# A change to a kernel

A Trainium2 kernel in raw Bass. Each change is traced through the code before it is run; then its result is given, and at the end why.

## The inputs

From the reference program:

~~~python
kernel_name = 'mk_xattn_seq_d2_seqx_r4_8b08bb'
~~~

The reference program's inputs, by name, type and shape:

~~~text
x: float32 [8, 112, 512]
ctx_2048: float32 [8, 375, 512]
mask_BxS2_bf1: bool [8, 375]
L0_xattn_ln1_w: float32 [512]
L0_xattn_ln1_b: float32 [512]
L0_xattn_q_w: float32 [512, 512]
L0_xattn_q_b: float32 [512]
L0_xattn_k_w: float32 [512, 512]
L0_xattn_k_b: float32 [512]
L0_xattn_v_w: float32 [512, 512]
L0_xattn_v_b: float32 [512]
L0_xattn_cproj_w: float32 [512, 512]
L0_xattn_cproj_b: float32 [512]
L0_xattn_ln2_w: float32 [512]
L0_xattn_ln2_b: float32 [512]
L0_xattn_fc_w: float32 [512, 2048]
L0_xattn_fc_b: float32 [2048]
L0_xattn_proj_w: float32 [2048, 512]
L0_xattn_proj_b: float32 [512]
L1_xattn_ln1_scale: float32 [512]
L1_xattn_ln1_offset: float32 [512]
L1_xattn_wq1: float32 [512, 2048]
L1_xattn_bq1: float32 [2048]
L1_xattn_wk1: float32 [512, 2048]
L1_xattn_bk1: float32 [2048]
L1_xattn_wv1: float32 [512, 2048]
L1_xattn_bv1: float32 [2048]
L1_xattn_wo1: float32 [2048, 512]
L1_xattn_bo1: float32 [512]
L1_xattn_bias_k1: float32 [1, 1, 16, 128]
L1_xattn_bias_v1: float32 [1, 1, 16, 128]
L1_xattn_ln2_scale: float32 [512]
L1_xattn_ln2_offset: float32 [512]
L1_xattn_wq2: float32 [512, 2048]
L1_xattn_bq2: float32 [2048]
L1_xattn_wk2: float32 [512, 2048]
L1_xattn_bk2: float32 [2048]
L1_xattn_wv2: float32 [512, 2048]
L1_xattn_bv2: float32 [2048]
L1_xattn_wo2: float32 [2048, 512]
L1_xattn_bo2: float32 [512]
L1_xattn_bias_k2: float32 [1, 1, 16, 128]
L1_xattn_bias_v2: float32 [1, 1, 16, 128]
L1_xattn_ln_mlp_scale: float32 [512]
L1_xattn_ln_mlp_offset: float32 [512]
L1_xattn_w_fc1: float32 [512, 2048]
L1_xattn_b_fc1: float32 [2048]
L1_xattn_w_fc2: float32 [2048, 512]
L1_xattn_b_fc2: float32 [512]
~~~

## The kernel

This version passes the check below. Parts that the changes do not touch are left out, as marked.

~~~python
from contextlib import ExitStack
import concourse.bass as bass
from concourse import mybir
F32 = mybir.dt.float32
F32R = mybir.dt.float32r
U8 = mybir.dt.uint8
ACT = mybir.ActivationFunctionType
ALU = mybir.AluOpType
AX_X = mybir.AxisListType.X
ds = bass.ds
P = 128
NB = 8
LQ = 112
LK = 375
KW = LK + 1
D = 512
DT = D // P
ROWS = NB * LQ
RT = ROWS // P
HALF = ROWS // 2
# ... lines 21 to 26 stand in the diff
EPS = 1e-5
LARGEST = 3.4028234663852886e38
A_Q0, A_K0, A_M0 = 0, 1, 2
# ... lines 30 to 36 left out
OUT_CHUNKS = [(0, 3), (3, 3), (6, 2)]
CHUNK_FREE = [-(-(b0 + nb) * LQ // P) for b0, nb in OUT_CHUNKS]
CHUNK_OF = [min(c for c, (b0, nb) in enumerate(OUT_CHUNKS) if (r + 1) * P <= (b0 + nb) * LQ) for r in range(RT)]
# ... lines 40 to 66 left out
class Place:
    def __init__(self, att, a, group, pair, parity, final=False):
        self.att, self.a, self.group, self.pair, self.parity = att, a, group, pair, parity
        self.b = 2 * pair + parity
        self.swap = isinstance(self.b, int) and self.b == NB - 1
        self.final_pair = final
        self.final = final and self.swap
        self.head = all(isinstance(i, int) and i == 0 for i in (group, pair))
        blocks = a * GROUPS + group
        self.batch = att.batch0 + blocks * NB + self.b
        self.same_parity = att.batch0 // 2 + blocks * PAIRS + pair
        self.block = blocks
        self.tile = self.batch * NT
# ... lines 80 to 85 stand in the diff
    def next(self):
        if self.swap:
            return Place(self.att, self.a, self.group + 1, 0, 0)
        if self.parity:
            return Place(self.att, self.a, self.group, self.pair + 1, 0, self.final_pair)
        return Place(self.att, self.a, self.group, self.pair, 1, self.final_pair)
    def before(self):
        if self.parity:
            return Place(self.att, self.a, self.group, self.pair, 0, self.final_pair)
        if self.head:
            return None
        if isinstance(self.pair, int) and self.pair == 0:
# ... lines 98 to 109 left out
    def split_own(self, t):
        return {2: (0, 1), 3: (2, 3)}.get(t, ()) if self.att.layer and self.loads else ()
# ... lines 112 to 119 left out
def wait(eng, sem, value):
    if isinstance(value, int) and value <= 0:
        return
    eng.wait_ge(sem, value)
def build(nc, x_in, ctx_in, kd_in_all, mask_in, blocks_a, blocks_b, vec_a, vec_b, value_rows, value_bias_rows, row_bias, eye, out):
    q_scr = nc.dram_tensor("q_scratch", [GROUPS, NB, P, NT * LQ], F32).ap()
    o_scr = nc.dram_tensor("o_scratch", [GROUPS, NB, P, NT * LQ], F32).ap()
    ctx_scr = nc.dram_tensor("context_halves", [NB, 2, P, DT * KW], F32).ap()
    kd_scr = nc.dram_tensor("context_by_key_halves", [NB, 2, P, 3 * D], F32).ap()
    pex_scr = nc.dram_tensor("extra_probability", [2 * GROUPS, NB, NT * LQ], F32).ap()
    with ExitStack() as ctx:
        def sb(name, shape, dt=F32):
# ... lines 132 to 160 stand in the diff
        pt = [[sb(f"pt{i}_{h}", [P, 3, NT * LQ], F32R) for h in ("hi", "lo")] for i in range(2)]
        extra_p = sb("extra_p", [LQ, 2 * NT])
# ... lines 163 to 169 stand in the diff
        eps_column, std, rstd = (row_columns[:, i * RT:(i + 1) * RT] for i in range(3))
        max_neg, prob_sum, prob_rcp = (row_columns[:, 3 * RT + 4 * i:3 * RT + 4 * i + 4] for i in range(3))
        def bank(name):
            return ctx.enter_context(nc.psum_tensor(name, [P, 512], F32))
# ... lines 174 to 178 left out
        ps_c = [ps_v, ps_o[1]]
        ps_s0, ps_t0, ps_o0 = [*ps_s, ps_t[1], ps_o[1]], ps_t[0], ps_o[0]
        vecs_in, mask_in_sem = sem("vecs_in"), sem("mask_in")
        x_in_sem = [sem(f"x_in{i}") for i in range(2)]
        ctx_in_sem = [sem(f"ctx_in{i}") for i in range(2)]
        vec_t, vec_ev, vec_split, xv_diff = (sem(n) for n in ("vec_t", "vec_ev", "vec_split", "xv_diff"))
        cleared = sem("cleared")
        w_in = [sem(f"w_in_{s}") for s in "ab"]
        w_hi = [sem(f"w_hi_{s}") for s in "ab"]
        w_lo = [sem(f"w_lo_{s}") for s in "ab"]
        ln_stat, ln_agg, ln_std, ln_rstd, ln_xhat, ln_turn, ln_act, ln_hi, ln_lo = (
            sem("ln_" + n) for n in ("stat", "agg", "std", "rstd", "xhat", "turn", "act", "hi", "lo"))
        bias_in, bias_add = sem("bias_in"), sem("bias_add")
        q_mm, q_act, q_hi, q_lo = (sem("q_" + n) for n in ("mm", "act", "hi", "lo"))
        q_out = [sem(f"q_out{i}") for i in range(4)]
        q_in = [sem(f"q_in{i}") for i in range(2)]
        cs_hi, cs_lo = sem("cs_hi"), sem("cs_lo")
        k_mm, k_hi, k_lo, k_extra = sem("k_mm"), sem("k_hi"), sem("k_lo"), sem("k_extra")
        v_mm, v_ev = sem("v_mm"), sem("v_ev")
        ctx_out, kd_in, kd_out, ct_in, ck_in, extra_out = (
            [sem(f"{n}{i}") for i in range(2)] for n in ("ctx_out", "kd_in", "kd_out", "ct_in", "ck_in", "extra_out"))
        kd_hi, kd_lo = sem("kd_hi"), sem("kd_lo")
        t_lo, c_mm, c_hi, c_lo = sem("t_lo"), sem("c_mm"), sem("c_hi"), sem("c_lo")
        early_hi, early_lo = sem("early_hi"), sem("early_lo")
        extra_ev, extra_in, z_term, z_mm, z_ev, z_out = (
            sem(n) for n in ("extra_ev", "extra_in", "z_term", "z_mm", "z_ev", "z_out"))
        s_mm, s_max, s_exp, s_rcp, s_norm = (sem("s_" + n) for n in ("mm", "max", "exp", "rcp", "norm"))
        key_masked = sem("key_masked")
        t_mm, t_ev, av_mm = sem("t_mm"), sem("t_ev"), sem("av_mm")
        o_ev, o_lo = sem("o_ev"), sem("o_lo")
        p_in = [sem(f"p_in{i}") for i in range(len(OUT_CHUNKS))]
        p_hi, p_lo = sem("p_hi"), sem("p_lo")
        y_mm, x_add = sem("y_mm"), sem("x_add")
        h_mm, h_act, h_hi, h_lo = (sem("h_" + n) for n in ("mm", "act", "hi", "lo"))
        stored = sem("stored")
        act_waited, dve_waited, pool_waited, sp_waited = (sem(n + "_waited") for n in ("act", "dve", "pool", "sp"))
        block = ctx.enter_context(nc.Block())
# ... lines 216 to 247 left out
        def pair_of(att, a, group, p, one_batch, final=False):
# ... lines 249 to 256 left out
        def batches(eng, a, prologue, one_batch, epilogue):
            def block(group, final=False):
# ... lines 259 to 265 left out
            for group in range(1, GROUPS - 1):
                block(group)
            block(GROUPS - 1, True)
            epilogue(Place(ATT1, a, GROUPS - 1, PAIRS - 1, 1, True))
        def fill(place, t, j):
            kind, *part = (FILL_FIRST if place.head and place.parity == 0 else FILL)[t][j]
# ... lines 272 to 274 left out
            return (None, None) if place.final else (VALUE, (place.next(), *part))
        def turn_bank(place, j):
            return ps_v if place.final and j % 2 else ps_t0
# ... lines 278 to 294 stand in the diff
            return ps_s[0] if place.final and t % 2 else ps_o[0]
        def hidden_place(c, f, half):
            n = MLP_CHUNKS[c][1]
# ... lines 298 to 318 left out
        def split_place(part, c):
            b0, nb = OUT_CHUNKS[c]
# ... lines 321 to 344 left out
        def cols(att):
            return col_b if att.layer else col_a
        @block.sync
        def _(sp):
            def load_block(slot, n, columns=range(NT)):
                if not exists(slot, n):
                    return
                src = (blocks_a, blocks_b)[slot][ds(n, 1)].rearrange("o p (k n) -> (o p) k n", k=DT)
# ... lines 353 to 370 left out
            def store_context(place):
                sp.wait_ge(cs_lo, DT * place.batch + DT)
                sp.sem_inc(sp_waited, 1)
                for s in range(2):
                    dst = ctx_scr[ds(place.b, 1), s].rearrange("o p f -> (o p) f")
                    sp.dma_start(dst, cs[place.parity][s][:, 0:DT * KW].bitcast(F32)).then_inc(ctx_out[place.parity], 16)
            def load_halves(place):
                for s in range(2):
                    src = ctx_scr[ds(place.b, 1), s].rearrange("o p f -> (o p) f")
                    sp.dma_start(cs[place.parity][s][:, 0:DT * KW].bitcast(F32), src).then_inc(ct_in[place.parity], 16)
            def load_by_key(place):
                for s in range(2):
                    src = kd_scr[ds(place.b, 1), s].rearrange("o p f -> (o p) f")
# ... lines 384 to 397 left out
            def query(layer, a, group, slot, n, step, norm=None, between=None):
                for i in range(2 * NT):
# ... lines 400 to 402 left out
                    dst = q_scr[ds(group, 1), half * 4:half * 4 + 4, :, t * LQ:(t + 1) * LQ]
# ... lines 404 to 415 left out
            def load_q(place):
                wait(sp, s_mm, place.att.units_before(place.tile - NT))
                src = q_scr[ds(place.group, 1), ds(place.b, 1)].rearrange("g b p f -> (g b p) f")
                sp.dma_start(q[place.parity][1].bitcast(F32), src).then_inc(q_in[place.parity], 16)
            def attend_first():
                def prologue(place):
                    for i in range(4):
                        sp.wait_ge(q_out[i], 32)
                    sp.sem_inc(sp_waited, 1)
                def one_batch(place):
                    if not place.final:
# ... lines 427 to 431 left out
                        load_block(1, 1)
                    if place.swap:
                        load_block(0, place.block_a + 2)
# ... lines 435 to 441 stand in the diff
                    src = o_scr[group, b0:b0 + nb].rearrange("b p f -> p b f")
# ... lines 443 to 453 stand in the diff
                    dst = pex_scr[ds(place.block, 1), ds(place.b, 1)].rearrange("o b (r t) -> r (o b t)", t=NT)
                    sp.dma_start(dst, extra_p[:, NT * place.parity:NT * place.parity + NT]).then_inc(extra_out[place.parity], 16)
                def load_extra(place):
# ... lines 457 to 467 stand in the diff
                    sp.sem_inc(sp_waited, 1)
                def prologue(place):
                    def between(i):
# ... lines 471 to 477 left out
                    sp.sem_inc(sp_waited, 1)
                def one_batch(place):
                    if place.after(2):
# ... lines 481 to 490 stand in the diff
                        sp.sem_inc(sp_waited, 1)
                        load_by_key(place.next())
                    if place.after(2):
                        load_q(place.after(2))
                    if place.loads:
                        load_block(1, place.block_b + 1)
                        load_block(0, place.block_a + 1)
                def epilogue(place):
                    sp.wait_ge(k_mm, place.tile + NT)
# ... lines 500 to 506 stand in the diff
                    src = kd_in_all[ds(2 * fg + parity, 1)].rearrange("o p f -> (o p) f")
                    sp.dma_start(ctx_raw[parity][:], src).then_inc(kd_in[parity], 16)
            def project(layer, a, group, slot, n, step, x0, norm=None):
                if layer == 0:
                    sp.wait_ge(cs_lo, DT * NB)
                    load_by_key_raw(0)
                if layer and group + 1 < GROUPS:
# ... lines 514 to 516 left out
                if layer and group + 1 < GROUPS:
                    load_block(slot, n + 2)
            def mlp(m, fg, e, x0, norm=None, before=None):
                na, nb = mlp_block(m, fg)
                if m == 0:
                    for parity in range(2):
                        sp.wait_ge(kd_lo, 6 * fg + 3 * parity + 3)
                        sp.sem_inc(sp_waited, 1)
                        for s in range(2):
                            dst = kd_scr[ds(2 * fg + parity, 1), s].rearrange("o p f -> (o p) f")
                            sp.dma_start(dst, ckd[parity][s][:].bitcast(F32)).then_inc(kd_out[parity], 16)
# ... lines 528 to 542 left out
            def load_x(i):
                r0, r1 = X_PARTS[i]
                src = x_in[r0 * P:r1 * P, :].rearrange("(r p) d -> p r d", p=P)
                sp.dma_start(x[:, r0:r1, :], src).then_inc(x_in_sem[i], 16)
            def load_first_block(slot):
                src = (blocks_a, blocks_b)[slot][0].rearrange("p (k n) -> p k n", k=DT)
# ... lines 549 to 627 left out
        def _(act):
            def split_hi(slot, n, subs, free):
                if not exists(slot, n) or not subs:
                    return
                act.wait_ge(w_in[slot], 16 * NT * (n + 1))
                for s in subs:
                    if free:
                        act.wait_ge(*free(s))
                    act.activation(w[slot][0][:, :, s * P:(s + 1) * P], w_raw[slot][:, :, s * P:(s + 1) * P],
                                   ACT.Identity).then_inc(w_hi[slot], 1)
# ... lines 638 to 750 left out
            def attend(a):
                def key_hi(place, t):
                    tile = place.tile + t
                    act.wait_ge(k_mm, tile + 1)
                    wait(act, s_mm, ATT1.units_before(tile - 1))
                    act.sem_inc(act_waited, 1)
                    act.activation(k[t % 2][0][:, 0:LK], ps_k[:, 0:LK], ACT.Identity,
                                   bias=col_b[:, ds(place.column((C_BK0, C_BK1), t), 1)]).then_inc(k_hi, 1)
                def turned(place, t):
                    act.wait_ge(t_mm, place.unit + t + 1)
                    if t == 0 and not place.head:
                        act.wait_ge(c_mm, NT * place.visit - NT)
                    act.activation(turned_place(0, place, t), ps_t[t % 2][:, 0:3 * LQ].rearrange("p (i r) -> p i r", i=3),
# ... lines 764 to 781 stand in the diff
                    buf = t % 2
                    act.wait_ge(s_max, place.unit + t + 1)
                    wait(act, t_mm, place.unit + t - 1)
                    act.activation(prob[buf][0:LQ, 0:KW], ps_s[buf][0:LQ, 0:KW], ACT.Exp,
                                   bias=max_neg[0:LQ, buf:buf + 1],
                                   accum_out=prob_sum[0:LQ, buf:buf + 1]).then_inc(s_exp, 1)
                def prologue(place):
# ... lines 789 to 802 left out
                    for i in range(2):
                        act.wait_ge(q_out[i], 16 * stores_before(i, 1, a, GROUPS - 1))
                    act.sem_inc(act_waited, 1)
                    last_query(query, a, between)
# ... lines 807 to 831 stand in the diff
                    act.wait_ge(c_mm, NT * place.visit)
                    act.activation(first_outputs_early(early[0]), landing(0).rearrange("p (b t r) -> p b t r", t=NT, r=LQ),
                                   ACT.Identity).then_inc(early_hi, 1)
                    for d in range(1, DT):
# ... lines 836 to 842 stand in the diff
                for c in range(len(OUT_CHUNKS)):
                    act.wait_ge(p_in[c], 16 * (GROUPS * a + group + 1))
                    act.wait_ge(*free[min(c, len(free) - 1)])
                    act.activation(chunk_place(0, group, c), landed_chunk(group, c), ACT.Identity).then_inc(p_hi, 1)
            def project(layer, a, group, slot, n, step, x0, norm=None):
                if layer and group + 1 < GROUPS:
                    outputs_hi(a, group + 1, *((y_mm, x0 + free) for free in CHUNK_FREE))
                if layer and group + 1 < GROUPS:
                    split_hi(slot, n + 1, range(4), lambda s: (y_mm, x0 + RT))
# ... lines 852 to 855 left out
            def mlp(m, fg, e, x0, norm=None, before=None):
                na, nb = mlp_block(m, fg)
                def by_key_hi(fg, part):
                    parity, cols = part // 3, slice(part % 3 * D, (part % 3 + 1) * D)
                    if part % 3 == 0:
                        act.wait_ge(kd_in[parity], 16 * fg + 16)
                        wait(act, kd_out[parity], 32 * fg)
                    act.activation(ckd[parity][0][:, cols], ctx_raw[parity][:, cols], ACT.Identity).then_inc(kd_hi, 1)
                for c, (r0, nr) in enumerate(MLP_CHUNKS):
                    for f in range(4):
# ... lines 866 to 868 left out
                        wait(act, h_lo, u - 1)
                        act.sem_inc(act_waited, 1)
# ... lines 871 to 898 left out
        def _(dve):
# ... lines 900 to 984 left out
            def attend_first():
# ... lines 986 to 1021 left out
                def one_batch(place):
                    for t in range(NT):
                        following = place.key(t + 1)
                        for j in range(SUB0):
# ... lines 1026 to 1032 left out
                            if (t, j) == (2, 0) and place.after(2):
                                wait(dve, k_mm, place.after(2).tile - NT)
                                dve.wait_ge(ctx_out[place.parity], 32 * place.pairs + 32)
# ... lines 1036 to 1044 left out
            def attend(a):
                def key_lo(place, t):
                    dve.wait_ge(k_hi, place.tile + t + 1)
                    dve.scalar_tensor_tensor(out=k[t % 2][1][:, 0:LK], in0=ps_k[:, 0:LK],
                                             scalar=col_b[:, ds(place.column((C_BK0, C_BK1), t), 1)],
                                             in1=k[t % 2][0][:, 0:LK], op0=ALU.add, op1=ALU.subtract).then_inc(k_lo, 1)
# ... lines 1051 to 1054 left out
                def normalized_1(place, t):
                    buf, col = t % 2, NT * place.parity + t
                    def extra_probability():
                        if t == 0 and not place.head:
                            dve.wait_ge(extra_out[place.parity], 16 * place.pairs)
                        dve.tensor_scalar(extra_p[:, col:col + 1], prob[buf][0:LQ, LK:KW], prob_rcp[0:LQ, buf:buf + 1], None,
                                          ALU.mult).then_inc(extra_ev, 1)
                    normalize(place.unit + t, prob[buf], buf, extra_probability)
                def turned_lo(place, t):
                    dve.wait_ge(t_ev, place.unit + t + 1)
# ... lines 1065 to 1084 stand in the diff
                            split_q(place)
                            key_lo(place, 0)
                            key_lo(place, 1)
# ... lines 1088 to 1094 left out
                        if t == 3:
                            turned_lo(place, 0)
                    last_query(query, a, between)
# ... lines 1098 to 1108 stand in the diff
                            turned_lo(*place.key(t + 1))
# ... lines 1110 to 1117 stand in the diff
                            split_q(place.next())
                def epilogue(place):
                    for d in range(DT):
# ... lines 1121 to 1126 left out
                    for t in range(NT):
                        output(place, t)
# ... lines 1129 to 1131 left out
            def outputs_lo(a, group, c):
                dve.wait_ge(p_hi, 3 * (GROUPS * a + group) + c + 1)
                dve.tensor_tensor(chunk_place(1, group, c), landed_chunk(group, c), chunk_place(0, group, c),
                                  ALU.subtract).then_inc(p_lo, 1)
            def add_y(r, e, x0):
                dve.wait_ge(y_mm, x0 + r + 1)
                dve.wait_ge(bias_add, RT * e + r + 1)
                wait(dve, x_add, x0 + r + 1 - RT)
                dve.tensor_tensor(x[:, r, :], ps_y[r % 4][:], x[:, r, :], ALU.add).then_inc(x_add, 1)
# ... lines 1141 to 1167 left out
            def mlp(m, fg, e, x0, norm=None, before=None):
# ... lines 1169 to 1172 left out
                def hidden(c):
                    r0, nr = MLP_CHUNKS[c]
                    wait(dve, y_mm, x0)
                    for f in range(4):
                        u = HIDDEN * (4 * m + fg) + 4 * c + f
                        hi, lo = (hidden_place(c, f, s) for s in range(2))
# ... lines 1179 to 1239 left out
        def _(pe):
            def product(out, stationary, moving, first, last):
                (w_h, w_l), (m_h, m_l) = stationary, moving
                pe.matmul(out, w_h, m_h, start=first, stop=False)
                pe.matmul(out, w_h, m_l, start=False, stop=False)
                return pe.matmul(out, w_l, m_h, start=False, stop=last)
# ... lines 1246 to 1298 left out
            def value(place, i, start=0, end=DT):
# ... lines 1300 to 1305 left out
                for c in range(start, end):
                    last = product(ps_v[0:n, :],
# ... lines 1308 to 1311 left out
            def attend_first():
                def score_quad(place, t):
# ... lines 1314 to 1317 left out
                    for i, (q_s, k_s) in enumerate(((0, 0), (0, 1), (1, 0))):
                        for j in range(SUB0):
                            rows = slice(HD0 * j, HD0 * (j + 1))
                            last = pe.matmul(ps_s0[j][0:LQ, 0:KW], q[place.parity][q_s][rows, t * LQ:(t + 1) * LQ],
# ... lines 1322 to 1324 left out
                def turn(place, t, j):
# ... lines 1326 to 1331 left out
                    for i, n in enumerate(n for _, n in KEY_TILES):
                        last = pe.transpose(turn_bank(place, j)[0:n, i * LQ:(i + 1) * LQ],
                                            prob_0[j][0:LQ, i * P:i * P + n], ident[0:LQ, 0:LQ])
                    last.then_inc(t_mm, 1)
                def weighted(place, t):
# ... lines 1337 to 1340 left out
                    for i, n in enumerate(n for _, n in KEY_TILES):
                        for j in range(SUB0):
                            rows = slice(HD0 * j, HD0 * (j + 1))
                            last = pe.matmul(ps_o0[rows, 0:LQ],
# ... lines 1345 to 1369 left out
            def attend(a):
                def scores(place, t):
# ... lines 1372 to 1376 left out
                    wait(pe, s_exp, unit - 1)
                    product(ps_s[buf][0:LQ, 0:KW], [q[place.parity][s][:, t * LQ:(t + 1) * LQ] for s in range(2)],
                            [k[buf][s][:] for s in range(2)], True, True).then_inc(s_mm, 1)
                def turn(place, t):
                    unit, buf = place.unit + t, t % 2
                    pe.wait_ge(s_norm, unit + 1)
                    wait(pe, t_ev, unit - 1)
                    if t >= 2 or not place.head or place.parity:
                        pe.wait_ge(t_lo, NT * place.visit + t - 1)
                    for i, (k0, n) in enumerate(KEY_TILES):
                        last = pe.transpose(ps_t[buf][0:n, i * LQ:(i + 1) * LQ], prob[buf][0:LQ, k0:k0 + n], ident[0:LQ, 0:LQ])
                    last.then_inc(t_mm, 1)
                def context_sum(place, d):
                    if d == 0 and place.head and place.parity == 0:
                        pe.wait_ge(q_act, 8 * (1 + 4 * (a + 1)))
                    if d == 0:
                        pe.wait_ge(t_lo, NT * place.visit + NT)
                        pe.wait_ge(ck_in[place.parity], 32 * place.pairs + 32)
                    if d >= 2 or not place.head or place.parity:
                        pe.wait_ge(c_lo, NT * place.visit + d - 1)
                    for i, (_, n) in enumerate(KEY_TILES):
                        last = product(ps_c[d % 2][:, 0:HALF],
                                       [ckd[place.parity][s][0:n, i * D + d * P:i * D + (d + 1) * P] for s in range(2)],
                                       [pt[place.parity][s][0:n, i, :] for s in range(2)], i == 0, i == 2)
                    last.then_inc(c_mm, 1)
                def head_output(place, t):
# ... lines 1403 to 1417 stand in the diff
                        if i == 1:
                            key(place, 0)
                        if i == 2:
# ... lines 1421 to 1426 left out
                        if i == 6:
                            turn(place, 0)
                    last_query(query, a, between)
# ... lines 1430 to 1448 stand in the diff
                    for t in range(NT):
                        head_output(place, t)
                batches(pe, a, prologue, one_batch, epilogue)
            def bank_read(r, x0):
                before = r - 4 if r >= 4 else (r + 4 if r + 4 < RT else r) - RT
                wait(pe, x_add, x0 + before + 1)
            def project(layer, a, group, slot, n, step, x0, norm=None):
                pe.wait_ge(w_lo[slot], 4 * n + 4)
                for r in range(RT):
# ... lines 1458 to 1460 left out
                    elif layer:
                        pe.wait_ge(p_lo, 3 * (GROUPS * a + group) + CHUNK_OF[r] + 1)
                    else:
# ... lines 1464 to 1470 stand in the diff
                    for t in range(NT):
                        last = product(ps_y[r % 4][:], [(early if from_early else act_t)[s][:, t, r * P:(r + 1) * P] for s in range(2)],
                                       [w[slot][s][:, t, :] for s in range(2)], t == 0, t == NT - 1)
                    last.then_inc(y_mm, 1)
                    if norm is not None and r >= 2:
                        turn_row(norm, r - 2)
            def mlp(m, fg, e, x0, norm=None, before=None):
                na, nb = mlp_block(m, fg)
                def up(c):
                    r0, nr = MLP_CHUNKS[c]
                    pe.wait_ge(ln_lo, RT * e + (r0 + nr) // P)
                    for f in range(4):
                        u = HIDDEN * (4 * m + fg) + 4 * c + f
                        pe.wait_ge(w_lo[0], 4 * na + f + 1)
                        wait(pe, h_act, u - 1)
                        for t in range(DT):
                            last = product(ps_s[f % 2][:, 0:nr], [w[0][s][:, t, f * P:(f + 1) * P] for s in range(2)],
                                           [act_t[s][:, t, r0:r0 + nr] for s in range(2)], t == 0, t == DT - 1)
                        last.then_inc(h_mm, 1)
                        for row in later_rows(before).get(f, ()) if c == 0 else ():
                            turn_row(before, row)
                def down(c):
# ... lines 1493 to 1495 left out
                    for i in range(nr // P):
                        r = r0 // P + i
                        bank_read(r, x0)
                        for f in range(4):
                            last = product(ps_y[r % 4][:], [hidden_place(c, f, s)[:, i * P:(i + 1) * P] for s in range(2)],
# ... lines 1501 to 1515 left out
def kernel(**inputs):
# ... lines 1517 to 1521 left out
    def blocks(weight):
# ... lines 1523 to 1566 left out
~~~

## The check

Each version is built for the chip and then run in the instruction-level simulator with its race detector on. The run must end, and the outputs must be finite and agree with the reference within bounds. A version can fail by a data race, a semaphore race, a deadlock, NaN or inf, wrong values, a read of memory that it has not written, or a refusal by the build. The simulator fills memory that was never written with NaN and refuses most reads of bytes that still belong to an earlier tile.

## Change 1, to the kernel above

~~~diff
--- before.py
+++ after.py
@@ -21,6 +21,7 @@
 KEY_TILES = [(0, 128), (128, 128), (256, LK - 256)]
 GROUPS = 4
 PAIRS = NB // 2
+QUADS = NB // 4
 NT = 4
 SUB0 = 4
 HD0, HD1 = 32, 128
@@ -80,6 +81,8 @@
         self.unit = att.units_before(self.tile)
         self.loads = isinstance(self.b, int) and self.b == 1 and not self.head
         self.pairs = blocks * PAIRS + pair
+        self.quads = blocks * QUADS + pair // 2
+        self.quarter = self.b % 4
         self.visit = blocks * NB + self.b
         self.block_a = A_K0 if att.layer == 0 else A_L1 + 2 + PER_LAYER * a + group
         self.block_b = B_V0 if att.layer == 0 else B_L1 + 2 + PER_LAYER * a + group
@@ -132,29 +135,41 @@
             return ctx.enter_context(nc.sbuf_tensor(name, shape, dt))
         def sem(name):
             return ctx.enter_context(nc.semaphore(name))
-        ctx_raw = [sb(f"ctx_raw{i}", [P, 3 * D]) for i in range(2)]
         x = sb("x", [P, RT, D])
         ident = sb("ident", [P, P])
         col_a = sb("col_a", [P, N_CA])
         col_b = sb("col_b", [P, 2 * N_CB1])
         xk = [sb(f"xk_{s}", [P, 32], F32R) for s in ("hi", "lo")]
         bias_row = sb("bias_row", [P, D])
-        mask_u8 = sb("mask_u8", [LQ, NB * LK], U8)
-        key_add = sb("key_add", [LQ, LK])
-        act_t = [sb(f"act_t_{s}", [P, DT, ROWS], F32R) for s in ("hi", "lo")]
+        with ExitStack() as first_use:
+            def passing(name, shape, dt=F32):
+                return first_use.enter_context(nc.sbuf_tensor(name, shape, dt))
+            act_t_hi = passing("act_t_hi", [P, DT, ROWS], F32R)
+            v = [passing(f"v{i}", [P, 3, D]) for i in range(2)]
+            prob_2 = passing("prob2", [P, LK])
+        sums_hi = sb("sums_hi", [P, DT, 4 * HALF], F32R)
+        with ExitStack() as first_use:
+            act_t_lo = passing("act_t_lo", [P, DT, ROWS], F32R)
+            ctx_raw = [passing(f"ctx_raw{i}", [P, 3 * D]) for i in range(2)]
+            prob_3 = passing("prob3", [P, LK])
+        sums_lo = sb("sums_lo", [P, DT, 4 * HALF], F32R)
+        act_t, sums = [act_t_hi, act_t_lo], [sums_hi, sums_lo]
+        with ExitStack() as first_use:
+            shared = passing("shared", [P, SUB0 * 3 * LQ])
+            mask_u8 = passing("mask_u8", [LQ, NB * LK], U8)
+            key_add = passing("key_add", [LQ, LK])
+        extra = sb("extra", [P, 4 * NT * LQ + 4 * LQ])
+        extra_b = extra[:, 0:4 * NT * LQ].rearrange("p (b r t) -> p b t r", b=4, t=NT)
+        term = extra[:, 4 * NT * LQ:].rearrange("p (b r) -> p b r", b=4)
         w_raw = [sb(f"w_raw_{s}", [P, DT, D]) for s in "ab"]
         w = [[sb(f"w_{s}_{h}", [P, DT, D], F32R) for h in ("hi", "lo")] for s in "ab"]
         cs = [[sb(f"cs{i}_{h}", [P, 3 * CHUNK_MAX], F32R) for h in ("hi", "lo")] for i in range(2)]
         q_all = sb("q", [P, 4 * NT * LQ], F32R)
         q = [[q_all[:, (2 * i + h) * NT * LQ:(2 * i + h + 1) * NT * LQ] for h in range(2)] for i in range(2)]
-        v = [sb(f"v{i}", [P, 3, D]) for i in range(2)]
         k = [[sb(f"k{i}_{h}", [P, KW], F32R) for h in ("hi", "lo")] for i in range(2)]
         prob = [sb(f"prob{i}", [P, D]) for i in range(2)]
-        prob_0 = [*prob, *(sb(f"prob{i}", [P, LK]) for i in (2, 3))]
-        shared = sb("shared", [P, SUB0 * 3 * LQ])
+        prob_0 = [*prob, prob_2, prob_3]
         prob_t = [shared[:, 3 * LQ * i:3 * LQ * (i + 1)] for i in range(SUB0)]
-        extra_b = shared[:, 0:2 * NT * LQ].rearrange("p (b r t) -> p b t r", b=2, t=NT)
-        term = [shared[:, 2 * LQ * (NT + i):2 * LQ * (NT + i + 1)].rearrange("p (b r) -> p b r", b=2) for i in range(2)]
         xhat = [shared[:, D * i:D * (i + 1)] for i in range(2)]
         ckd = [[sb(f"ckd{i}_{h}", [P, 3 * D], F32R) for h in ("hi", "lo")] for i in range(2)]
         early = [ckd[0][h][:, 0:DT * EARLY_ROWS].rearrange("p (t r) -> p t r", t=DT) for h in range(2)]
@@ -163,7 +178,7 @@
         extra_delta = sb("extra_delta", [P, 32])
         o_all = sb("o", [P, 2 * D])
         o = [o_all[:, D * i:D * (i + 1)] for i in range(2)]
-        o_pair = o_all[:, 0:2 * NT * LQ].rearrange("p (b t r) -> p b t r", b=2, t=NT)
+        o_head = [o_all[:, HALF * i:HALF * (i + 1)].rearrange("p (b r) -> p b r", b=4) for i in range(2)]
         stats = sb("stats", [P, RT, 6])
         mean_var = sb("mean_var", [P, RT, 2])
         row_columns = sb("row_columns", [P, 3 * RT + 3 * 4])
@@ -278,17 +293,15 @@
         def chunks(place, t):
             if place.before() is None:
                 return ()
-            if place.parity == 0:
+            if place.quarter != 1 or place.head:
                 return (t,)
             return {2: (0, 1), 3: (2, 3)}.get(t, ())
         def heads(place, t):
-            return (2 * t, 2 * t + 1) if place.parity and not place.head and t < 2 else ()
-        def second_late(place, t):
-            return place.final and t == 1
-        def pair_before(place):
+            return (2 * t, 2 * t + 1) if place.quarter == 1 and not place.head and t < 2 else ()
+        def quad_before(place):
             return place.before().before()
         def heads_view(tile, t):
-            return tile.rearrange("p (b t r) -> p b t r", b=2, t=NT)[:, :, t, :]
+            return tile.rearrange("p (b t r) -> p b t r", b=4, t=NT)[:, :, t, :]
         def turned_place(part, place, t):
             return pt[place.parity][part][:, :, t * LQ:(t + 1) * LQ]
         def final_bank(place, t):
@@ -435,7 +448,7 @@
                         load_block(1, place.block_b + 2)
                 batches_first(sp, prologue, one_batch)
             def land(group, a):
-                sp.wait_ge(z_out, 16 * (PAIRS * GROUPS * a + PAIRS * (group + 1)))
+                sp.wait_ge(z_out, 16 * NT * QUADS * (GROUPS * a + group + 1))
                 for c, (b0, nb) in enumerate(OUT_CHUNKS):
                     if group:
                         sp.wait_ge(p_lo, 3 * (GROUPS * a + group - 1) + c + 1)
@@ -443,11 +456,12 @@
                     sp.sem_inc(sp_waited, 1)
                     sp.dma_start(landing(c).rearrange("p (b f) -> p b f", b=nb), src).then_inc(p_in[c], 16)
             def attend(a):
-                def store_pair(place):
-                    sp.wait_ge(z_ev, NT * place.pairs + NT)
+                def store_head(place, t):
+                    sp.wait_ge(z_ev, NT * place.quads + t + 1)
                     sp.sem_inc(sp_waited, 1)
-                    dst = o_scr[ds(place.group, 1), ds(2 * place.pair, 2)].rearrange("g b p f -> p (g b) f")
-                    sp.dma_start(dst, o_all[:, 0:2 * NT * LQ].rearrange("p (b f) -> p b f", b=2)).then_inc(z_out, 16)
+                    b0 = place.b - place.quarter
+                    dst = o_scr[place.group, b0:b0 + 4, :, t * LQ:(t + 1) * LQ].rearrange("b p r -> p b r")
+                    sp.dma_start(dst, o_head[t % 2]).then_inc(z_out, 16)
                 def store_extra(place):
                     sp.wait_ge(extra_ev, NT * place.visit + NT)
                     sp.sem_inc(sp_waited, 1)
@@ -457,11 +471,10 @@
                     for i in range(2):
                         sp.wait_ge(extra_out[i], 16 * place.pairs + 16)
                     sp.sem_inc(sp_waited, 1)
-                    if not place.head:
-                        sp.wait_ge(z_term, NT * place.pairs)
-                        sp.sem_inc(sp_waited, 1)
-                    src = pex_scr[ds(place.block, 1), ds(2 * place.pair, 2)].rearrange("o b f -> o (b f)")
-                    sp.dma_start(shared[:, 0:2 * NT * LQ], src.partition_broadcast(P)).then_inc(extra_in, 16)
+                    wait(sp, z_term, NT * place.quads)
+                    sp.sem_inc(sp_waited, 1)
+                    src = pex_scr[ds(place.block, 1), ds(place.b - 3, 4)].rearrange("o b f -> o (b f)")
+                    sp.dma_start(extra[:, 0:4 * NT * LQ], src.partition_broadcast(P)).then_inc(extra_in, 16)
                 def q_stored(group):
                     for i in range(4):
                         sp.wait_ge(q_out[i], 16 * stores_before(i, 1, a, group))
@@ -481,10 +494,12 @@
                         sp.wait_ge(k_mm, place.tile + NT)
                         sp.sem_inc(sp_waited, 1)
                         load_halves(place.after(2))
+                    for head in heads(place, 0):
+                        store_head(quad_before(place), head)
                     store_extra(place)
-                    if place.parity:
-                        if not place.head:
-                            store_pair(pair_before(place))
+                    for head in heads(place, 1):
+                        store_head(quad_before(place), head)
+                    if place.quarter == 3:
                         load_extra(place)
                     if not place.final and not (place.head and place.parity == 0):
                         sp.wait_ge(c_mm, NT * place.visit)
@@ -500,7 +515,8 @@
                     sp.sem_inc(sp_waited, 1)
                     land(0, a)
                     load_block(0, place.block_a + 2)
-                    store_pair(place)
+                    for t in range(NT):
+                        store_head(place, t)
                 batches(sp, a, prologue, one_batch, epilogue)
             def load_by_key_raw(fg):
                 for parity in range(2):
@@ -764,18 +780,17 @@
                                    ACT.Identity).then_inc(t_ev, 1)
                 def sum_hi(place, d):
                     act.wait_ge(c_mm, NT * place.visit + d + 1)
-                    if d == 0 and place.parity == 0 and not place.head:
-                        act.wait_ge(z_mm, NT * place.pairs)
-                    act.activation(act_t[0][:, d, place.parity * HALF:(place.parity + 1) * HALF], ps_c[d % 2][:, 0:HALF],
+                    if d == 0 and place.quarter == 0 and not place.head:
+                        act.wait_ge(z_mm, NT * place.quads)
+                    act.activation(sums[0][:, d, place.quarter * HALF:(place.quarter + 1) * HALF], ps_c[d % 2][:, 0:HALF],
                                    ACT.Identity).then_inc(c_hi, 1)
                 def extra_term(place, t):
                     col = NT * place.group + t
                     if t == 0:
-                        act.wait_ge(extra_in, 16 * place.pairs + 16)
-                    if t >= 2 or not place.head:
-                        act.wait_ge(z_ev, NT * place.pairs + t - 1)
+                        act.wait_ge(extra_in, 16 * place.quads + 16)
+                    wait(act, z_ev, NT * place.quads + t)
                     act.sem_inc(act_waited, 1)
-                    act.activation(term[t % 2], extra_b[:, :, t, :], ACT.Identity,
+                    act.activation(term, extra_b[:, :, t, :], ACT.Identity,
                                    bias=col_b[:, ds(N_CB1 * place.a + C_BV1 + col, 1)],
                                    scale=extra_delta[:, ds(16 * place.a + col, 1)]).then_inc(z_term, 1)
                 def exp(place, t):
@@ -807,25 +822,23 @@
                 def one_batch(place):
                     for t in range(NT):
                         for head in heads(place, t)[0:1]:
-                            extra_term(pair_before(place), head)
+                            extra_term(quad_before(place), head)
                         if place.key(t + 3):
                             key_hi(*place.key(t + 3))
-                        for head in () if second_late(place, t) else heads(place, t)[1:2]:
-                            extra_term(pair_before(place), head)
+                        for head in heads(place, t)[1:2]:
+                            extra_term(quad_before(place), head)
                         for d in chunks(place, t):
                             sum_hi(place.before(), d)
                         if place.key(t + 1):
                             turned(*place.key(t + 1))
                         if place.key(t + 2):
                             exp(*place.key(t + 2))
-                        for head in heads(place, t)[1:2] if second_late(place, t) else ():
-                            extra_term(pair_before(place), head)
                         if place.split_column(t) is not None:
                             split_hi(0, place.block_a + 1, [place.split_column(t)],
                                      lambda s: (k_mm, place.tile + NT * (1 - place.parity) + s + 1))
                         if t == 1 and not place.final:
                             split_q(place.next())
-                        split_hi(1, place.block_b, place.split_own(t), lambda s: (z_mm, NT * place.pairs))
+                        split_hi(1, place.block_b, place.split_own(t), lambda s: (z_mm, NT * place.quads))
                 def epilogue(place):
                     sum_hi(place, 0)
                     act.wait_ge(p_in[0], 16 * (GROUPS * a + 1))
@@ -836,7 +849,7 @@
                         sum_hi(place, d)
                     for t in range(NT):
                         extra_term(place, t)
-                    outputs_hi(a, 0, (z_mm, NT * place.pairs + NT))
+                    outputs_hi(a, 0, (z_mm, NT * place.quads + NT))
                     split_hi(1, place.block_b + 1, range(4), None)
                 batches(act, a, prologue, one_batch, epilogue)
             def outputs_hi(a, group, *free):
@@ -1065,20 +1078,19 @@
                     dve.tensor_tensor(turned_place(1, place, t), ps_t[t % 2][:, 0:3 * LQ].rearrange("p (i r) -> p i r", i=3),
                                       turned_place(0, place, t), ALU.subtract).then_inc(t_lo, 1)
                 def sum_lo(place, d):
-                    cols = slice(place.parity * HALF, (place.parity + 1) * HALF)
+                    cols = slice(place.quarter * HALF, (place.quarter + 1) * HALF)
                     dve.wait_ge(c_hi, NT * place.visit + d + 1)
-                    dve.tensor_tensor(act_t[1][:, d, cols], ps_c[d % 2][:, 0:HALF], act_t[0][:, d, cols],
+                    dve.tensor_tensor(sums[1][:, d, cols], ps_c[d % 2][:, 0:HALF], sums[0][:, d, cols],
                                       ALU.subtract).then_inc(c_lo, 1)
                 def output(place, t):
-                    dve.wait_ge(z_mm, NT * place.pairs + t + 1)
-                    dve.wait_ge(z_term, NT * place.pairs + t + 1)
-                    if t == 0 and not place.head:
-                        dve.wait_ge(z_out, 16 * place.pairs)
-                    if t == 0 and place.head:
+                    dve.wait_ge(z_mm, NT * place.quads + t + 1)
+                    dve.wait_ge(z_term, NT * place.quads + t + 1)
+                    wait(dve, z_out, 16 * (NT * place.quads + t - 1))
+                    if t < 2 and place.block == GROUPS * a and place.quads == QUADS * place.block:
                         for i in (2, 3):
                             dve.wait_ge(q_out[i], 16 * stores_before(i, 1, a + 1, 0))
-                    dve.tensor_tensor(o_pair[:, :, t, :], final_bank(place, t)[:, 0:2 * LQ].rearrange("p (b r) -> p b r", b=2),
-                                      term[t % 2], ALU.add).then_inc(z_ev, 1)
+                    dve.tensor_tensor(o_head[t % 2], final_bank(place, t)[:, 0:HALF].rearrange("p (b r) -> p b r", b=4),
+                                      term, ALU.add).then_inc(z_ev, 1)
                 def prologue(place):
                     def between(t):
                         if t == 0:
@@ -1098,11 +1110,11 @@
                 def one_batch(place):
                     for t in range(NT):
                         for head in heads(place, t)[0:1]:
-                            output(pair_before(place), head)
+                            output(quad_before(place), head)
                         if place.key(t + 3):
                             key_lo(*place.key(t + 3))
-                        for head in () if second_late(place, t) else heads(place, t)[1:2]:
-                            output(pair_before(place), head)
+                        for head in heads(place, t)[1:2]:
+                            output(quad_before(place), head)
                         for d in chunks(place, t):
                             sum_lo(place.before(), d)
                         if place.key(t + 1):
@@ -1110,8 +1122,6 @@
                         if place.key(t + 2):
                             maximum(*place.key(t + 2))
                             normalized_1(*place.key(t + 2))
-                        for head in heads(place, t)[1:2] if second_late(place, t) else ():
-                            output(pair_before(place), head)
                         if place.split_column(t) is not None:
                             split_lo(0, place.block_a + 1, [place.split_column(t)])
                         if t == 1 and not place.final:
@@ -1403,15 +1413,12 @@
                     pe.wait_ge(w_lo[1], 4 * place.block_b + t + 1)
                     if place.final and t % 2:
                         pe.wait_ge(s_exp, place.unit + NT)
-                    if place.final and t > 1:
-                        pe.wait_ge(z_ev, NT * place.pairs + t - 1)
-                    elif not place.final and (t or not place.head):
-                        pe.wait_ge(z_ev, NT * place.pairs + t)
+                    wait(pe, z_ev, NT * place.quads + (t - 1 if place.final and t else t))
                     for c in range(DT):
                         if t == 0:
                             pe.wait_ge(c_lo, NT * place.visit + c + 1)
-                        last = product(final_bank(place, t)[:, 0:2 * LQ], [w[1][s][:, c, t * P:(t + 1) * P] for s in range(2)],
-                                       [heads_view(act_t[s][:, c, :], t) for s in range(2)], c == 0, c == DT - 1)
+                        last = product(final_bank(place, t)[:, 0:HALF], [w[1][s][:, c, t * P:(t + 1) * P] for s in range(2)],
+                                       [heads_view(sums[s][:, c, :], t) for s in range(2)], c == 0, c == DT - 1)
                     last.then_inc(z_mm, 1)
                 def prologue(place):
                     def between(i):
@@ -1430,19 +1437,17 @@
                 def one_batch(place):
                     for t in range(NT):
                         for head in heads(place, t)[0:1]:
-                            head_output(pair_before(place), head)
+                            head_output(quad_before(place), head)
                         if place.key(t + 3):
                             key(*place.key(t + 3))
-                        for head in () if second_late(place, t) else heads(place, t)[1:2]:
-                            head_output(pair_before(place), head)
+                        for head in heads(place, t)[1:2]:
+                            head_output(quad_before(place), head)
                         for d in chunks(place, t):
                             context_sum(place.before(), d)
                         if place.key(t + 1):
                             turn(*place.key(t + 1))
                         if place.key(t + 2):
                             scores(*place.key(t + 2))
-                        for head in heads(place, t)[1:2] if second_late(place, t) else ():
-                            head_output(pair_before(place), head)
                 def epilogue(place):
                     for d in range(DT):
                         context_sum(place, d)
@@ -1464,7 +1469,7 @@
                         pe.wait_ge(o_lo, NT * -(-(r + 1) * P // LQ))
                     if group == 0 and r == 2:
                         if layer:
-                            pe.wait_ge(z_ev, NT * PAIRS * GROUPS * (a + 1))
+                            pe.wait_ge(z_ev, NT * QUADS * GROUPS * (a + 1))
                         else:
                             pe.wait_ge(o_lo, NT * NB)
                     bank_read(r, x0)
~~~

### Trace

1. Hunks in order.
 - `QUADS = 2`; `Place` gains `quads`, `quarter`.
 - SBUF: `act_t_hi`, `v`, `prob_2` share bytes with `sums_hi`; `act_t_lo`, `ctx_raw`, `prob_3` with `sums_lo`; `shared`, `mask_u8`, `key_add` with `extra`. `extra_b` and `term` move to `extra`; `term` becomes one buffer.
 - `o_pair` becomes `o_head[2]`, 448 columns each.
 - `chunks`, `heads`, `quad_before`, `heads_view`: four batches at a time; `second_late` goes.
 - SP: `land` count, `store_head` per head, `load_extra` at quarter 3, `heads` in `one_batch`, epilogue.
 - ACT: `sum_hi`, `extra_term`, order in `one_batch`, epilogue waits.
 - DVE: `sum_lo`, `output`, order. PE: `head_output` N = 448, order, `z_ev` total.

2. `quads` and `quarter`. For b = 0..7, pair = 0,0,1,1,2,2,3,3, so pair // 2 = 0,0,0,0,1,1,1,1 and quarter = 0..3 twice. `blocks * QUADS + pair // 2` counts quads without gaps. The loops that build `pair` are partly left out, but `group` comes from a Python `range` and `place.quarter` is used as a Python index only where b is an int.

3. First overlay. `with nc.sbuf_tensor(...)` frees its bytes on exit, so the next `sb` starts where the closed block started. `act_t_hi` is 4*896*4 = 14336 bytes, `v` 2*3*512*4 = 12288, `prob_2` 1500: 28124. `sums_hi` is 4*1792*4 = 28672. It covers everything beneath it, and the next tensor begins past them. `sums_lo` over 14336 + 12288 + 1500 = 28124 is the same. These two overlays stay inside their cover.

4. Third overlay. `shared` is 4*3*112*4 = 5376 bytes. `mask_u8` is `[LQ, NB * LK]` in U8: 8*375 = 3000. `key_add` is `[LQ, LK]` in F32: 1500. Together 9876 bytes, with `key_add` at about 8376 to 9876. The cover `extra` is (4*4*112 + 4*112)*4 = 2240*4 = 8960 bytes. The cover is 916 bytes shorter than what was freed. The next allocation is `w_raw = [sb(f"w_raw_{s}", ...)]`, so `w_raw_a` starts at about 8960 (alignment of tens of bytes changes nothing). Columns from about 146 to 374 of `key_add` are therefore the same bytes as about the first 229 floats of `w_raw_a`, on partitions 0 to 111.

5. Are both live together? `w_raw[0]` is the landing buffer of every slot-0 block: `load_block(0, ...)` writes it by DMA, and `split_hi` reads `w_raw[slot][:, :, s * P:(s + 1) * P]` after `w_in`. During the first attention, `attend_first` on SP does `if place.swap: load_block(0, place.block_a + 2)`, so slot 0 is reloaded while that attention runs. `key_add` holds LK columns, one batch's mask, while `mask_u8` holds all eight; it has to be refilled batch after batch, under `key_masked`. The filling lines are left out. The printed semaphores name `w_in`, `w_hi`, `w_lo` for `w_raw` and `key_masked` for the mask; no printed changed line adds a wait between a mask write and a slot-0 load or split. The diff adds no such wait, and the old layout needed none since the buffers were disjoint. DMA completion and engine progress are ordered by semaphores, so with no such wait seen a mask write and a weight load or split in these bytes are likely unordered. This is likely a data race in layer 0, and would also damage weights or masks.

6. `act_t` lifetimes under `sums`. `sums_hi` is first written by `sum_hi` of batch 0 in layer 1. `act_t` feeds the queries: `context_sum` has `if d == 0 and place.head and place.parity == 0: pe.wait_ge(q_act, 8 * (1 + 4 * (a + 1)))`, so the last query product precedes the first `c_mm`. `sum_hi` follows `c_mm`. After attention, `act_t` is rewritten by `outputs_hi(a, 0, (z_mm, NT * place.quads + NT))` after the last head product. Early landing goes to other buffers as far as printed. Closed by those waits.

7. Head order. At quarter 1, t = 0 issues heads 0, 1 and t = 1 heads 2, 3; `chunks` delays quarter 0's sums to t = 2, 3. `sum_hi` waits `z_mm >= NT * place.quads` at quarter 0, which is all heads of earlier quads, issued before it. `quad_before` at b = 5 is b = 3, whose sums were issued at b = 4. For the first quad of group 1, b = 1 gives b = 7 of group 0. The epilogue does the last quad. No cycle found.

8. `head_output`: 448 fp32 columns fit one 2 KiB bank; `heads_view` over 1792 columns gives b = 4, r = 112. `context_sum` chunk banks are `ps_v`, `ps_o[1]`, `final_bank` is `ps_o[0]` or `ps_s[0]`. The non-final wait `z_ev >= NT*quads + t` frees the bank. In the final place, t = 2 reuses `ps_o[0]` after `z_ev` of head 0, with wait value t - 1 = 1. Good.

9. `term` is single: `wait(act, z_ev, NT * place.quads + t)` waits until head t - 1 has been read. `load_extra` waits `z_term >= NT * place.quads`, so the earlier quad's reads are over. Closed.

10. `z_out`. Output 2 does `wait(dve, z_out, 16 * (NT * place.quads + t - 1))`, for quad 0 that is 16. Store 0 is issued at `z_ev >= 1` and store 1 at `z_ev >= 2`; SP does not wait for store 0 to land before issuing store 1. Both raise the one `z_out`. The Trainium skill's DMA page warns that two DMAs in flight on one semaphore can fill the count together: eight increments from each reach 16 while store 0 still reads `o_head[0]`. Output 2 then overwrites it. Formerly one store was outstanding per pair. This is a second fault, a semaphore race, but met only in layer 1.

11. Does SP stall? At quarter 1 heads 0, 1 are stored before `store_extra`, heads 2, 3 after it. Output 3 needs 32, from stores 0 and 1, both already issued. `extra_ev` follows at DVE t = 1 after output 3. No deadlock.

12. Weighing. The overlap of `key_add` with `w_raw_a` is an arithmetic fact of the printed sizes and is met in the first attention; the shared `z_out` comes much later, in layer 1. Whether the first report is the unordered access or wrong values depends on unseen mask lines, but a race detector with two unsynchronised writers in the same bytes should report first. The forecast is a failure by data race, with the `z_out` semaphore race as the next candidate.

Verdict before the run: it fails with a data race (chance of passing: 7 in 100).

### Result

The version read memory that it had not written, or went out of bounds.

~~~text
RuntimeError: Attempt to read data for sbuf tensor w_raw_a (id: 27) accessed memory that's potentially conflicting with
  - key_add (line 146, 
~~~

## Trying a fix

Step 4 found this fault: the cover `extra` (8960 bytes) ends inside `key_add` (about 8376 to 9876), so `w_raw_a` shares bytes with it, as the truncated message names them. The cover must grow. Step 10's separate `z_out` fault is mended too, with one semaphore per buffer.

~~~diff
--- before.py
+++ after.py
@@ -159,7 +159,7 @@
             mask_u8 = passing("mask_u8", [LQ, NB * LK], U8)
             key_add = passing("key_add", [LQ, LK])
-        extra = sb("extra", [P, 4 * NT * LQ + 4 * LQ])
+        extra = sb("extra", [P, 2480])
         extra_b = extra[:, 0:4 * NT * LQ].rearrange("p (b r t) -> p b t r", b=4, t=NT)
-        term = extra[:, 4 * NT * LQ:].rearrange("p (b r) -> p b r", b=4)
+        term = extra[:, 4 * NT * LQ:4 * NT * LQ + 4 * LQ].rearrange("p (b r) -> p b r", b=4)
         w_raw = [sb(f"w_raw_{s}", [P, DT, D]) for s in "ab"]
         w = [[sb(f"w_{s}_{h}", [P, DT, D], F32R) for h in ("hi", "lo")] for s in "ab"]
@@ -216,6 +216,7 @@
         t_lo, c_mm, c_hi, c_lo = sem("t_lo"), sem("c_mm"), sem("c_hi"), sem("c_lo")
         early_hi, early_lo = sem("early_hi"), sem("early_lo")
-        extra_ev, extra_in, z_term, z_mm, z_ev, z_out = (
-            sem(n) for n in ("extra_ev", "extra_in", "z_term", "z_mm", "z_ev", "z_out"))
+        extra_ev, extra_in, z_term, z_mm, z_ev = (
+            sem(n) for n in ("extra_ev", "extra_in", "z_term", "z_mm", "z_ev"))
+        z_out = [sem(f"z_out{i}") for i in range(2)]
         s_mm, s_max, s_exp, s_rcp, s_norm = (sem("s_" + n) for n in ("mm", "max", "exp", "rcp", "norm"))
         key_masked = sem("key_masked")
@@ -449,5 +450,6 @@
                 batches_first(sp, prologue, one_batch)
             def land(group, a):
-                sp.wait_ge(z_out, 16 * NT * QUADS * (GROUPS * a + group + 1))
+                for i in range(2):
+                    sp.wait_ge(z_out[i], 16 * (NT // 2) * QUADS * (GROUPS * a + group + 1))
                 for c, (b0, nb) in enumerate(OUT_CHUNKS):
                     if group:
@@ -462,5 +464,5 @@
                     b0 = place.b - place.quarter
                     dst = o_scr[place.group, b0:b0 + 4, :, t * LQ:(t + 1) * LQ].rearrange("b p r -> p b r")
-                    sp.dma_start(dst, o_head[t % 2]).then_inc(z_out, 16)
+                    sp.dma_start(dst, o_head[t % 2]).then_inc(z_out[t % 2], 16)
                 def store_extra(place):
                     sp.wait_ge(extra_ev, NT * place.visit + NT)
@@ -1086,5 +1088,5 @@
                     dve.wait_ge(z_mm, NT * place.quads + t + 1)
                     dve.wait_ge(z_term, NT * place.quads + t + 1)
-                    wait(dve, z_out, 16 * (NT * place.quads + t - 1))
+                    wait(dve, z_out[t % 2], 16 * (NT // 2 * place.quads + t // 2))
                     if t < 2 and place.block == GROUPS * a and place.quads == QUADS * place.block:
                         for i in (2, 3):
~~~

With 2480 floats `extra` takes 9920 bytes and covers the 9876 freed, with 44 bytes for alignment. `term` keeps its 448 columns. Each `z_out` semaphore has one store in flight, because `output` waits for the last store from its buffer; `land` waits for both. The layout grows by 960 bytes in a nearly full SBUF, and one semaphore is added. Landing places and norm lines that are left out may still conflict with the new overlays. Chance of passing: 68 in 100.

The patched version passed the check.

The run confirms that the refusal is gone with the longer `extra`, and that the version with two `z_out` semaphores passes; no run tested the semaphore hunks alone, so their need is not proven, and the patched version was not run on a chip. The patch cures the overlap at a cost of 960 bytes per partition and one semaphore, and keeps the four-batch heads. "A nearly full SBUF" rests partly on left-out sizes.

## Why change 1 failed

The rule is the check's own: most reads of bytes that still belong to an earlier tile are refused. Freed bytes that the covering tensor does not span go to the next allocation. Two tensors may share bytes if their accesses are ordered and each read finds its own tensor's last write still there. Before the change the masks and the weight landing buffer were separate allocations, so nothing had to order their uses.

For `z_out`, the wait of output 2 counts on the 16 increments of store 0. An increment that a wait does not count is safe when it is ordered after the wait or after the counted increments; those of store 1 had neither order. No run reported this.

A chip would likely be harmed by the overlap too, since masks and weights would share physical bytes there; not run.

The trace in hindsight. Steps 4 and 5 found the cause, with correct arithmetic in step 4. Step 12 chose the wrong report: "a race detector with two unsynchronised writers in the same bytes should report first". The check also states that the simulator "refuses most reads of bytes that still belong to an earlier tile", and that rule was the one that spoke.

Step 5 also called the accesses unordered while the mask-filling lines are left out. The overlap needed no such claim: an ordered write of one tensor followed by a read of the other, not written again in between, is refused as well.

Step 10's second fault stands in the failing code. Whether it would have been reported is not known, since the run stopped at the overlap and the patched version mended both at once.

To carry over. When a change reuses freed buffers under one covering tensor, add up the freed bytes against the cover, and find which tensor is allocated next and whether both are still in use. If it overlaps a live one, expect a data race or the memory check's refusal of a read of another tile's bytes, the latter even where the accesses are ordered, unless each tensor is written again before it is read.
